# One MetaFormer block: depthwise convolution, then a quantised feed-forward network

A Trainium2 kernel in raw Bass, and a series of changes to it. Each change is traced through the code, then its result is given.

The kernel walks 448 chunks of eight image columns through a pipeline of steps, with the steady part in a loop of 56 steps. The scalar and vector engines normalise each chunk into `images`, the tensor engine convolves two images at a time with banded matrices that are first built and stored in `bands`, and the scalar engine writes the convolved channels back into `images`. Pool adds that result to a second copy of x in the seven-slot ring `xf`; the vector engine normalises and quantises the chunk, and the tensor engine runs both feed-forward products. Pool then issues a DMA that accumulates `y` into the `xf` slot, and the sync engine stores the slot to `out`. Every engine runs its own instruction stream, and counting semaphores order the streams.

## The reference

~~~python
import numpy as np
import jax
import jax.numpy as jnp
def _softmax(x, axis=-1):
    return jax.nn.softmax(x, axis=axis)
def _gelu(x):
    return jax.nn.gelu(x, approximate=True)
def _silu(x):
    return jax.nn.silu(x)
def _sigmoid(x):
    return jax.nn.sigmoid(x)
def _layernorm(x, axis=-1, eps=1e-5):
    m = jnp.mean(x, axis=axis, keepdims=True)
    v = jnp.var(x, axis=axis, keepdims=True)
    return (x - m) / jnp.sqrt(v + eps)
def _scatter_add(tgt, idx, src, axis=0):
    return tgt.at[idx].add(src)
def _segment_sum(src, seg, n):
    return jax.ops.segment_sum(src, seg, n)
kernel_name = 'mk_metaformer_d1_conv_nhwc96_1182cf'
def setup_inputs(seed: int = 0):
    np.random.seed(seed)
    _w = jnp.asarray
    def _rec_inputs():
        import jax
        import jax.numpy as jnp
        _gk = jax.random.key(seed)
        x = 0.0001108 + 1 * jax.random.normal(jax.random.fold_in(_gk, 1), (32, 112, 112, 96), jnp.float32)
        return x
    x = _rec_inputs()
    def _L0_conv_setup():
        import jax, jax.numpy as jnp
        import numpy as np
        CH = 96
        key = jax.random.key(seed)
        x = jax.random.normal(key, (32, 112, 112, CH), dtype=jnp.float32)
        base = jnp.array([[1.0, 0.0, -1.0], [0.0, 1.0, 0.0], [-1.0, 0.0, 1.0]], dtype=jnp.float32)
        kernel = jnp.tile(base[:, :, None, None], (1, 1, 1, CH))
        return {'x': x, 'kernel': kernel}
    _L0_conv_all = _L0_conv_setup()
    _L0_conv_in = {k: v for k, v in _L0_conv_all.items() if k in ('kernel', )}
    del _L0_conv_all
    def _L0_ffn_setup():
        import jax, jax.numpy as jnp
        import numpy as np
        def _float_quantize(x, exp_bits, man_bits):
            bias = 2 ** (exp_bits - 1) - 1
            _, e = jnp.frexp(x)
            e = e - 1
            e = jnp.maximum(e, 1 - bias)
            scale = jnp.exp2((e - man_bits).astype(x.dtype))
            q = jnp.round(x / scale) * scale
            max_val = jnp.asarray((2.0 - 2.0 ** (-man_bits)) * 2.0 ** bias, x.dtype)
            q = jnp.where(jnp.abs(q) > max_val, jnp.sign(q) * jnp.inf, q)
            return jnp.where(x == 0, jnp.zeros_like(x), q)
        EXP_MUL, MAN_MUL = (5, 2)
        EXP_ACC, MAN_ACC = (5, 10)
        q_mul = lambda x: _float_quantize(x, EXP_MUL, MAN_MUL)
        q_acc = lambda x: _float_quantize(x, EXP_ACC, MAN_ACC)
        def _qlinear(x, W, b):
            y = q_acc(jnp.einsum('bsk,nk->bsn', q_mul(x), q_mul(W)))
            return q_acc(y + q_mul(b))
        key = jax.random.key(seed)
        ks = jax.random.split(key, 5)
        n_embd, hidden = (96, 4 * 96)
        B, S = (16, 4096)
        s_in = 1.0 / np.sqrt(n_embd)
        s_h = 1.0 / np.sqrt(hidden)
        return {'x': jax.random.normal(ks[0], (B, S, n_embd), jnp.float32), 'W1': jax.random.normal(ks[1], (hidden, n_embd), jnp.float32) * s_in, 'b1': jax.random.normal(ks[2], (hidden,), jnp.float32) * s_in, 'W2': jax.random.normal(ks[3], (n_embd, hidden), jnp.float32) * s_h, 'b2': jax.random.normal(ks[4], (n_embd,), jnp.float32) * s_h}
    _L0_ffn_all = _L0_ffn_setup()
    _L0_ffn_in = {k: v for k, v in _L0_ffn_all.items() if k in ('W1', 'b1', 'W2', 'b2', )}
    del _L0_ffn_all
    return {
        "x": x,
        "L0_conv_kernel": _L0_conv_in["kernel"],
        "L0_ffn_W1": _L0_ffn_in["W1"],
        "L0_ffn_b1": _L0_ffn_in["b1"],
        "L0_ffn_W2": _L0_ffn_in["W2"],
        "L0_ffn_b2": _L0_ffn_in["b2"],
    }
def reference(x, L0_conv_kernel, L0_ffn_W1, L0_ffn_b1, L0_ffn_W2, L0_ffn_b2):
    import jax
    import jax.numpy as jnp
    def _L0_conv_ref(x, kernel):
        import jax, jax.numpy as jnp
        import numpy as np
        CH = 96
        y = jax.lax.conv_general_dilated(x, kernel, window_strides=(1, 1), padding='SAME', dimension_numbers=('NHWC', 'HWIO', 'NHWC'), feature_group_count=CH)
        return y + x
    def _L0_ffn_ref(x, W1, b1, W2, b2):
        import jax, jax.numpy as jnp
        import numpy as np
        def _float_quantize(x, exp_bits, man_bits):
            bias = 2 ** (exp_bits - 1) - 1
            _, e = jnp.frexp(x)
            e = e - 1
            e = jnp.maximum(e, 1 - bias)
            scale = jnp.exp2((e - man_bits).astype(x.dtype))
            q = jnp.round(x / scale) * scale
            max_val = jnp.asarray((2.0 - 2.0 ** (-man_bits)) * 2.0 ** bias, x.dtype)
            q = jnp.where(jnp.abs(q) > max_val, jnp.sign(q) * jnp.inf, q)
            return jnp.where(x == 0, jnp.zeros_like(x), q)
        EXP_MUL, MAN_MUL = (5, 2)
        EXP_ACC, MAN_ACC = (5, 10)
        q_mul = lambda x: _float_quantize(x, EXP_MUL, MAN_MUL)
        q_acc = lambda x: _float_quantize(x, EXP_ACC, MAN_ACC)
        def _qlinear(x, W, b):
            y = q_acc(jnp.einsum('bsk,nk->bsn', q_mul(x), q_mul(W)))
            return q_acc(y + q_mul(b))
        h = jax.nn.relu(_qlinear(x, W1, b1))
        y = _qlinear(h, W2, b2)
        return y
    def _gn(v, G=32, eps=1e-5):
        B_, H_, W_, C_ = v.shape
        g = v.reshape(B_, H_, W_, G, C_ // G)
        m = jnp.mean(g, axis=(1, 2, 4), keepdims=True)
        s = jnp.var(g, axis=(1, 2, 4), keepdims=True)
        return ((g - m) / jnp.sqrt(s + eps)).reshape(v.shape)
    def _ln_c(v, eps=1e-6):
        m = jnp.mean(v, axis=-1, keepdims=True)
        s = jnp.var(v, axis=-1, keepdims=True)
        return (v - m) / jnp.sqrt(s + eps)
    def _ln_t(v, eps=1e-5):
        m = jnp.mean(v, axis=-1, keepdims=True)
        s = jnp.var(v, axis=-1, keepdims=True)
        return (v - m) / jnp.sqrt(s + eps)
    def _to_tokens(v):
        B_, H_, W_, C_ = v.shape
        return v.reshape(B_, H_ * W_, C_)
    def _from_tokens(t, like):
        return t.reshape(like.shape)
    x = x + _L0_conv_ref(_ln_c(x), L0_conv_kernel)
    t = _to_tokens(x)
    t = t + _L0_ffn_ref(_ln_t(t), L0_ffn_W1, L0_ffn_b1, L0_ffn_W2, L0_ffn_b2)
    x = _from_tokens(t, x)
    return x
_drawn_inputs = setup_inputs
def setup_inputs(seed=0):
    import zlib
    import numpy as np
    out = dict(_drawn_inputs(seed))
    spreads = {}
    factors = {'L0_ffn_b2': 4.08}
    for name, (base, spread) in spreads.items():
        noise = np.random.default_rng([zlib.crc32(name.encode()), seed]).standard_normal(out[name].shape)
        drawn = base * np.exp(spread * noise) if base else spread * noise
        out[name] = jnp.asarray(drawn.astype(out[name].dtype))
    for name, factor in factors.items():
        out[name] = (out[name] * factor).astype(out[name].dtype)
    return out
~~~

## The kernel

This version passes the check below.

~~~python
from contextlib import ExitStack
import concourse.bass as bass
from concourse import mybir
F32 = mybir.dt.float32
F16 = mybir.dt.float16
BF16 = mybir.dt.bfloat16
F8 = mybir.dt.float8e5
I16 = mybir.dt.int16
U16 = mybir.dt.uint16
ALU = mybir.AluOpType
ACT = mybir.ActivationFunctionType
DY = 3
DX = 3
PAIR = 2
CG = 1
TAPS = PAIR * DX
IMGS = 2
CW = 8
HALF = CW // 2
BAND_RING = 3
NORM_RING = 2
FFN_RING = 7
ACT_COLS = 4
EPS_C = 1e-6
EPS_T = 1e-5
ROUND8 = 2.0 ** 31
def metaformer(nc, x, conv_kernel, w1, b1, w2, b2, bands, out):
    B, H, W, C = x.shape
    HID = w1.shape[0]
    P = 128
    J = HID // P
    CHUNKS = W // CW
    UNIT = IMGS * CHUNKS
    GROUPS = C // PAIR
    NB = C * DX
    TOK = CW * H
    assert W % CW == 0 and C % PAIR == 0 and HID % P == 0 and HALF * H <= 512 and PAIR * IMGS * W <= 512
    assert B % IMGS == 0 and 2 * GROUPS % BAND_RING == 0
    assert 2 * UNIT % NORM_RING == 0 and 2 * UNIT % FFN_RING == 0
    with ExitStack() as ctx:
        def sb(name, shape, dt):
            return ctx.enter_context(nc.sbuf_tensor(name, shape, dt))
        def ps(name, shape, dt=F32):
            return ctx.enter_context(nc.psum_tensor(name, shape, dt))
        def sem(name):
            return ctx.enter_context(nc.semaphore(name))
        images = sb("images", [H, 2, IMGS, C, W], F32)
        xf = sb("xf", [P, FFN_RING, CW, C], F32)
        xn = sb("xn", [H, NORM_RING, CW, C], F32)
        band_ring = sb("band_ring", [H, BAND_RING, TAPS, H], F32)
        hid = sb("hid", [P, 2, J * TOK + P - H], F16)
        xt = sb("xt", [P, 2, TOK // 2], U16)
        xq = sb("xq", [H, 2, HALF, P], BF16)
        y = sb("y", [H, 2, CW, C], F16)
        w1t = sb("w1t", [C, HID], F16)
        w2t = sb("w2t", [P, J, C], F16)
        b1q = sb("b1q", [P, J], F32)
        b2q = sb("b2q", [H, C], F16)
        ident = sb("ident", [P, P], BF16)
        stats = sb("stats", [H, 2, 2, CW, 3], F32)
        std = sb("std", [H, 2, 2, CW], F32)
        rstd = sb("rstd", [H, 2, 2, CW], F32)
        neg_mean = sb("neg_mean", [H, 2, CW], F32)
        eps = sb("eps", [H, 2], F32)
        unused = sb("unused", [H, 1], F32)
        conv_ps = ps("conv_ps", [P, 2, 512])
        hid_ps = ps("hid_ps", [P, 2, 2, 512])
        xt_ps = ps("xt_ps", [P, 1024], BF16)
        y_ps = ps("y_ps", [P, 512])
        xq_8 = xq[:, :, :, :].bitcast(F8).rearrange("p b v (c o) -> p b v c o", o=2)
        xt_8 = xt[:, :, :].bitcast(F8).rearrange("p b (v h o) -> p b v o h", v=HALF, o=2)
        STAGED_FROM = UNIT
        band_stage = images[:, 1, :, :, :].rearrange("p i c w -> p (i c w)")[:, 0:NB // 2 * H] \
            .rearrange("p (g n h) -> p g n h", g=GROUPS // 2, h=H)
        xf_flat = xf[:, :, :, :].rearrange("p r w c -> p (r w c)")
        free = [0]
        def staged(parts, n):
            a = xf_flat[0:parts, free[0]:free[0] + n]
            free[0] += n
            assert free[0] <= FFN_RING * CW * C
            return a
        ones = staged(H, 2 * H)
        PARTS = 3
        part_rows = [slice(32 * k, 32 * k + DY) for k in range(PARTS)]
        KP = 32 * (PARTS - 1) + DY
        shift = staged(KP, H).bitcast(BF16)
        is_centre = staged(KP, 1)
        taps_in = staged(KP, NB)
        taps = staged(KP, NB)
        part = staged(KP, NB).bitcast(BF16)[:, 0:NB]
        taps_16 = staged(KP, NB).bitcast(BF16)[:, 0:NB]
        w1f = staged(P, J * C).rearrange("p (j c) -> p j c", j=J)
        w2f = staged(C, HID)
        w_16 = staged(P, HID).bitcast(BF16)[:, 0:HID]
        w_8 = staged(P, HID).bitcast(F8)[:, 0:HID]
        b1_in = staged(P, J)
        b1_8 = staged(P, J).bitcast(F8)[:, 0:J]
        b2_in = staged(H, C)
        b2_8 = staged(H, C).bitcast(F8)[:, 0:C]
        SETUP_COLS = 2
        SETUPS = H // SETUP_COLS
        band_ps = [bank[0:H, 0:SETUP_COLS * NB // 2] for bank in (conv_ps[:, 0], conv_ps[:, 1], y_ps)]
        w1_in, w2_in, small_in, taps_sem = sem("w1_in"), sem("w2_in"), sem("small_in"), sem("taps_in")
        consts = sem("consts")
        prep = sem("prep")
        w_mm, w_copied = sem("w_mm"), sem("w_copied")
        band_mm = sem("band_mm")
        band_col = [sem("band_col_dve"), sem("band_col_act")]
        bands_out = [sem(f"bands_out{i}") for i in range(2)]
        xn_in = [sem(f"xn_in{i}") for i in range(NORM_RING)]
        xf_in = [sem(f"xf_in{i}") for i in range(FFN_RING)]
        x_out = [sem(f"x_out{i}") for i in range(FFN_RING)]
        band_in = [sem(f"band_in{i}") for i in range(BAND_RING)]
        conv_mm, conv_saved, with_conv = sem("conv_mm"), sem("conv_saved"), sem("with_conv")
        stats_done, std_done, rstd_done, neg_done = sem("stats_done"), sem("std_done"), sem("rstd_done"), sem("neg_done")
        normed = [sem("normed_act"), sem("normed_dve")]
        xq_done, xt_mm, xt_copied = sem("xq_done"), sem("xt_mm"), sem("xt_copied")
        hid_mm, hid_cast, hid_biased, hid_quant = sem("hid_mm"), sem("hid_cast"), sem("hid_biased"), sem("hid_quant")
        y_mm, y_cast, y_biased = sem("y_mm"), sem("y_cast"), sem("y_biased")
        summed = [sem(f"summed{i}") for i in range(2)]
        LOOP = 2 * UNIT
        FFN_AT = UNIT
        CONV_AT = -2
        NORM_AT = -UNIT - 2
        LOOP_AT = FFN_AT + 4
        TOTAL = B * CHUNKS
        LAST = max(0, (TOTAL + NORM_AT - 2 - LOOP_AT) // LOOP)
        END = FFN_AT + TOTAL + 4
        def ffn_in(t):
            return 0 <= t - FFN_AT < TOTAL
        def norm_in(t):
            return 0 <= t - NORM_AT < TOTAL
        def conv_channels(t):
            m, k = divmod(t - CONV_AT, UNIT)
            return range(C * k // UNIT, C * (k + 1) // UNIT) if 0 <= m < B // IMGS else range(0)
        def saved_in(t, lo, hi):
            return [ch // PAIR for ch in conv_channels(t)[lo:hi] if ch % PAIR == PAIR - 1]
        def wait(eng, s, n):
            if not (isinstance(n, int) and n <= 0):
                eng.wait_ge(s, n)
        def chunk_at(e):
            k = e % CHUNKS
            return (e // UNIT) % 2, e // CHUNKS % IMGS, slice(CW * k, CW * k + CW)
        def dma_count(r, e, ring, per=LOOP):
            return (per // ring) * 16 * r + 16 * (e // ring + 1)
        def run(eng, step):
            for c in range(NORM_AT - 1, LOOP_AT):
                step(0, c, c)
            if LAST:
                with eng.Fori(0, LAST) as r:
                    for c in range(LOOP_AT, LOOP_AT + LOOP):
                        step(r, c, c)
            for c in range(LOOP_AT, END - LOOP * LAST):
                step(LAST, c, LOOP * LAST + c)
        with nc.Block() as block:
            @block.gpsimd
            def _(pool):
                for i, v in enumerate((EPS_T, EPS_C)):
                    op = pool.memset(eps[:, i:i + 1], v)
                op.then_inc(consts, 1)
                pool.memset(ones, 1.0).then_inc(consts, 1)
                pool.memset(ident[:, :], 1.0).then_inc(consts, 1)
                pool.memset(shift, 0.0).then_inc(consts, 1)
                pool.memset(taps_16, 0.0).then_inc(consts, 1)
                pool.wait_ge(consts, 5)
                for k, rows in enumerate(part_rows):
                    if k:
                        pool.wait_ge(consts, 5 + 2 * k)
                    pool.affine_select(out=shift[rows, :], in_=ones[rows, :], pattern=[[1, 2 * H]],
                                       compare_op=ALU.is_equal, fill=0.0, base=-(H - 2),
                                       channel_multiplier=-1).then_inc(consts, 1)
                    pool.affine_select(out=is_centre[rows, :], in_=ones[rows, 0:1], pattern=[[1, 1]],
                                       compare_op=ALU.is_equal, fill=0.0, base=1,
                                       channel_multiplier=-1).then_inc(consts, 1)
                pool.wait_ge(consts, 11)
                pool.affine_select(out=ident[:, :], in_=ident[:, :], pattern=[[1, P]], compare_op=ALU.is_equal,
                                   fill=0.0, base=0, channel_multiplier=-1).then_inc(consts, 1)
                pool.memset(xq[:, :, :, C:P], 0.0).then_inc(consts, 1)
                pool.memset(hid[:, :, J * TOK:], 0.0).then_inc(consts, 1)
                def add_conv(r, c, t):
                    e = c + 2 - FFN_AT
                    b, i, cols = chunk_at(e)
                    if e % UNIT == 0:
                        wait(pool, conv_saved, GROUPS * (2 * r + e // UNIT + 1))
                    if ffn_in(t - 1):
                        wait(pool, hid_biased, J * (LOOP * r + c - FFN_AT))
                    pool.wait_ge(xf_in[e % FFN_RING], dma_count(r, e, FFN_RING))
                    x2 = xf[0:H, e % FFN_RING]
                    pool.tensor_tensor(x2, x2, images[:, b, i, :, cols].rearrange("p c w -> p w c"), ALU.add).then_inc(with_conv, 1)
                def add_ffn(r, c, t):
                    e = c - FFN_AT
                    wait(pool, y_biased, LOOP * r + e + 1)
                    if ffn_in(t + 2):
                        wait(pool, with_conv, LOOP * r + e + 5)
                        pool.tensor_tensor(unused[:, :], eps[:, 0:1], eps[:, 1:2], ALU.add)
                    pool.dma_start(xf[0:H, e % FFN_RING], y[:, c % 2], accum_op=ALU.add).then_inc(summed[e % 2], 16)
                def step(r, c, t):
                    if ffn_in(t + 2):
                        add_conv(r, c, t)
                    if ffn_in(t - 2):
                        add_ffn(r, c - 2, t)
                run(pool, step)
            @block.sync
            def _(sp):
                for rows in part_rows:
                    sp.dma_start(taps_in[rows, :].rearrange("p (d c) -> p d c", d=DX),
                                 conv_kernel.rearrange("y x i c -> y x (i c)")).then_inc(taps_sem, 16)
                sp.dma_start(w1f, w1.rearrange("(j p) c -> p j c", p=P)).then_inc(w1_in, 16)
                with nc.allow_non_contiguous_dma(reason="384 biases, once"):
                    sp.dma_start(b1_in[:, :], b1.rearrange("(j p) -> p j", p=P)).then_inc(small_in, 16)
                sp.dma_start(b2_in, b2.rearrange("(a c) -> a c", a=1).broadcast_to([H, C])).then_inc(small_in, 16)
                sp.dma_start(w2f, w2).then_inc(w2_in, 16)
                def chunk_of(dram, r, e):
                    n, cols = e // CHUNKS, chunk_at(e)[2]
                    if isinstance(r, int):
                        return dram[2 * IMGS * r + n, :, cols, :]
                    return dram[bass.ds(2 * IMGS * r + n, 1), :, cols, :].rearrange("b h w c -> (b h) w c")
                def step(r, c, t):
                    if norm_in(t + 1):
                        e = c + 1 - NORM_AT
                        for s in normed:
                            wait(sp, s, LOOP * r + e - NORM_RING + 1)
                        sp.dma_start(xn[:, e % NORM_RING], chunk_of(x, r, e)).then_inc(xn_in[e % NORM_RING], 16)
                    if ffn_in(t + 3):
                        e = c + 3 - FFN_AT
                        wait(sp, x_out[e % FFN_RING], dma_count(r, e - FFN_RING, FFN_RING))
                    if ffn_in(t - 3):
                        e = c - 3 - FFN_AT
                        wait(sp, summed[e % 2], 16 * (LOOP // 2 * r + e // 2 + 1))
                        sp.dma_start(chunk_of(out, r, e), xf[0:H, e % FFN_RING]).then_inc(x_out[e % FFN_RING], 16)
                    if ffn_in(t + 3):
                        e = c + 3 - FFN_AT
                        sp.dma_start(xf[0:H, e % FFN_RING], chunk_of(x, r, e)).then_inc(xf_in[e % FFN_RING], 16)
                    for ch in conv_channels(t + 1):
                        if ch % PAIR == 0:
                            n = GROUPS * ((c + 1 - CONV_AT) // UNIT) + ch // PAIR
                            wait(sp, conv_mm, 2 * GROUPS * r + n - BAND_RING + 1)
                            sp.dma_start(band_ring[:, n % BAND_RING], bands[ch // PAIR]) \
                                .then_inc(band_in[n % BAND_RING], 16)
                first = NORM_AT - 1
                for half in range(2):
                    for c in range(first, first + 2):
                        step(0, c, c)
                    first += 2
                    for s in band_col:
                        sp.wait_ge(s, SETUPS // 2 * (half + 1))
                    lo = GROUPS // 2 * half
                    sp.dma_start(bands[lo:lo + GROUPS // 2].rearrange("g h n k -> h g n k"), band_stage) \
                        .then_inc(bands_out[half], 16)
                for c in range(first, LOOP_AT):
                    if c == CONV_AT - 1:
                        for s in bands_out:
                            sp.wait_ge(s, 16)
                    step(0, c, c)
                if LAST:
                    with sp.Fori(0, LAST) as r:
                        for c in range(LOOP_AT, LOOP_AT + LOOP):
                            step(r, c, c)
                for c in range(LOOP_AT, END - LOOP * LAST):
                    step(LAST, c, LOOP * LAST + c)
                for i in range(FFN_RING):
                    sp.wait_ge(x_out[i], dma_count(0, TOTAL - 1 - (TOTAL - 1 - i) % FFN_RING, FFN_RING))
            @block.tensor
            def _(pe):
                pe.wait_ge(consts, 14)
                pe.wait_ge(prep, 2)
                for j in range(J):
                    mm = pe.matmul(hid_ps[0:C, 0, 0, P * j:P * j + P], w_16[:, C * j:C * j + C], ident[:, :],
                                   start=True, stop=True)
                mm.then_inc(w_mm, 1)
                pe.wait_ge(prep, 4)
                for j in range(J):
                    mm = pe.matmul(hid_ps[:, 1, 0, C * j:C * j + C], w_16[0:C, P * j:P * j + P], ident[0:C, 0:C],
                                   start=True, stop=True)
                mm.then_inc(w_mm, 1)
                pe.wait_ge(prep, 31)
                for n in range(2 * SETUPS):
                    half, i = divmod(n, SETUPS)
                    if n >= 3:
                        pe.wait_ge(band_col[(n - 3) % 2], (n - 3) // 2 + 1)
                    for a in range(SETUP_COLS):
                        h = SETUP_COLS * i + a
                        mm = pe.matmul(band_ps[n % 3][:, NB // 2 * a:NB // 2 * (a + 1)],
                                       shift[:, H - 1 - h:2 * H - 1 - h],
                                       taps_16[:, NB // 2 * half:NB // 2 * (half + 1)], start=True, stop=True)
                    mm.then_inc(band_mm, 1)
                pe.wait_ge(w_copied, 2)
                for s in band_col:
                    pe.wait_ge(s, SETUPS)
                def to_channels(r, c):
                    e = c - FFN_AT
                    wait(pe, xq_done, LOOP * r + e + 1)
                    wait(pe, xt_copied, LOOP * r + e)
                    for v in range(HALF):
                        mm = pe.matmul(xt_ps[:, H * v:H * v + H], xq[:, c % 2, v, :], ident[0:H, 0:H],
                                       start=True, stop=True, is_transpose=True)
                    mm.then_inc(xt_mm, 1)
                def ffn1_free(r, c, j):
                    if j == 0:
                        wait(pe, xt_copied, LOOP * r + c - FFN_AT + 1)
                    wait(pe, hid_cast, J * (LOOP * r + c - FFN_AT) + max(0, j - 1))
                def ffn1(r, c, j):
                    k = (J * (c - FFN_AT) + j) % 2
                    for u in range(2):
                        mm = pe.matmul(hid_ps[:, k, u, 0:HALF * H], w1t[:, P * j:P * j + P],
                                       xt_8[0:C, c % 2, HALF // 2 * u:HALF // 2 * (u + 1)], start=True, stop=True)
                    mm.then_inc(hid_mm, 1)
                def ffn2(r, c, u):
                    n = 2 * (LOOP * r + c - FFN_AT) + u
                    if u == 0:
                        wait(pe, hid_quant, LOOP * r + c - FFN_AT + 1)
                    wait(pe, y_cast, n)
                    for w in range(HALF):
                        tok = (HALF * u + w) * H
                        for j in range(J):
                            mm = pe.matmul(y_ps[:, C * w:C * w + C], hid[:, c % 2, TOK * j + tok:TOK * j + tok + P],
                                           w2t[:, j, :], start=(j == 0), stop=(j == J - 1))
                    mm.then_inc(y_mm, 1)
                def conv(r, c, ch, next_waits):
                    m = (c - CONV_AT) // UNIT
                    g, i = divmod(ch, PAIR)
                    n = GROUPS * m + g
                    if i == 0:
                        if g == 0:
                            for s in normed:
                                wait(pe, s, LOOP * r + UNIT * (m + 1))
                        wait(pe, conv_saved, 2 * GROUPS * r + n - 1)
                        pe.wait_ge(band_in[n % BAND_RING], dma_count(r, n, BAND_RING, 2 * GROUPS))
                    dst = conv_ps[0:H, n % 2, IMGS * W * i:IMGS * W * (i + 1)].rearrange("p (m w) -> p m w", m=IMGS)
                    for dx in (1, 0, 2):
                        if dx == 2 and next_waits:
                            next_waits()
                        lo, hi = max(0, 1 - dx), min(W, W + 1 - dx)
                        mm = pe.matmul(dst[:, :, lo:hi], band_ring[:, n % BAND_RING, PAIR * dx + i, :],
                                       images[:, m % 2, :, ch, lo + dx - 1:hi + dx - 1], start=(dx == 1),
                                       stop=(dx == 2), skip_group_check=True)
                    if i == PAIR - 1:
                        mm.then_inc(conv_mm, 1)
                def convs(r, c, t, lo, hi, next_waits=None):
                    chans = conv_channels(t)[lo:hi]
                    for ch in chans:
                        conv(r, c, ch, next_waits if ch == chans[-1] else None)
                    if next_waits and not len(chans):
                        next_waits()
                def step(r, c, t):
                    now, before = ffn_in(t), ffn_in(t - 1)
                    if now:
                        to_channels(r, c)
                    convs(r, c, t, 0, 1, (lambda: ffn1_free(r, c, 0)) if now else None)
                    if now:
                        ffn1(r, c, 0)
                        ffn1(r, c, 1)
                    convs(r, c, t, 1, 3, (lambda: ffn1_free(r, c, 2)) if now else None)
                    if now:
                        ffn1(r, c, 2)
                    if before:
                        ffn2(r, c - 1, 0)
                    convs(r, c, t, 3, C)
                    if before:
                        ffn2(r, c - 1, 1)
                run(pe, step)
            @block.scalar
            def _(act):
                act.wait_ge(w_mm, 1)
                nc.scalar.activation(w1t[:, :], hid_ps[0:C, 0, 0, 0:HID], ACT.Identity).then_inc(w_copied, 1)
                act.wait_ge(w_mm, 2)
                nc.scalar.activation(w2t[:, :, :], hid_ps[:, 1, 0, 0:J * C].rearrange("p (j c) -> p j c", j=J),
                                     ACT.Identity).then_inc(w_copied, 1)
                for n in range(1, 2 * SETUPS, 2):
                    i = n % SETUPS
                    act.wait_ge(band_mm, n + 1)
                    if n == SETUPS + 1:
                        act.wait_ge(bands_out[0], 16)
                    nc.scalar.activation(band_stage[:, :, :, SETUP_COLS * i:SETUP_COLS * (i + 1)],
                                         band_ps[n % 3].rearrange("p (h g n) -> p g n h", h=SETUP_COLS, n=TAPS),
                                         ACT.Identity).then_inc(band_col[1], 1)
                def copy_xt(r, c):
                    e = c - FFN_AT
                    wait(act, xt_mm, LOOP * r + e + 1)
                    nc.scalar.activation(xt[:, c % 2], xt_ps[:, 0:TOK // 2].bitcast(U16),
                                         ACT.Identity).then_inc(xt_copied, 1)
                def cast_hid(r, c, j):
                    k = (J * (c - FFN_AT) + j) % 2
                    wait(act, hid_mm, J * (LOOP * r + c - FFN_AT) + j + 1)
                    if j == 0:
                        wait(act, y_mm, 2 * (LOOP * r + c - FFN_AT) - 2)
                    nc.scalar.activation(hid[:, c % 2, TOK * j:TOK * (j + 1)].rearrange("p (u n) -> p u n", u=2),
                                         hid_ps[:, k, :, 0:HALF * H], ACT.Identity).then_inc(hid_cast, 1)
                def cast_y(r, c, u):
                    n = 2 * (LOOP * r + c - FFN_AT) + u
                    wait(act, y_mm, n + 1)
                    if u == 0:
                        wait(act, summed[(c - FFN_AT) % 2], dma_count(r, c - FFN_AT - 2, 2))
                    nc.scalar.activation(y[:, c % 2, HALF * u:HALF * u + HALF, :],
                                         y_ps[0:H, 0:HALF * C].rearrange("p (w c) -> p w c", c=C),
                                         ACT.Identity).then_inc(y_cast, 1)
                def normalise(r, c):
                    e = c - NORM_AT
                    b, i, cols = chunk_at(e)
                    wait(act, neg_done, LOOP * r + e + 1)
                    wait(act, with_conv, LOOP * r + e - LOOP + 1)
                    if e == STAGED_FROM:
                        for s in bands_out:
                            act.wait_ge(s, 16)
                    for w in range(ACT_COLS):
                        op = nc.scalar.activation(images[:, b, i, :, cols.start + w], xn[:, e % NORM_RING, w, :],
                                                  ACT.Identity, bias=neg_mean[:, c % 2, w:w + 1],
                                                  scale=rstd[:, c % 2, 1, w:w + 1])
                    op.then_inc(normed[0], 1)
                def save_conv(r, c, t, lo, hi):
                    m = (c - CONV_AT) // UNIT
                    for g in saved_in(t, lo, hi):
                        n = GROUPS * m + g
                        wait(act, conv_mm, 2 * GROUPS * r + n + 1)
                        nc.scalar.activation(
                            images[:, m % 2, :, PAIR * g:PAIR * (g + 1), :].rearrange("p i c w -> p c i w"),
                            conv_ps[0:H, n % 2, 0:PAIR * IMGS * W].rearrange("p (c i w) -> p c i w", c=PAIR,
                                                                             i=IMGS),
                            ACT.Identity).then_inc(conv_saved, 1)
                def deviation(r, c, t):
                    wait(act, stats_done, LOOP * r + c - NORM_AT + 1)
                    for i, there in enumerate((ffn_in(t + 1), norm_in(t))):
                        if there:
                            op = nc.scalar.activation(std[:, c % 2, i, :], stats[:, c % 2, i, :, 2], ACT.Sqrt,
                                                      bias=eps[:, i:i + 1], scale=1.0 / C)
                    op.then_inc(std_done, 1)
                def step(r, c, t):
                    now, before, norm = ffn_in(t), ffn_in(t - 1), norm_in(t)
                    if now:
                        copy_xt(r, c)
                    save_conv(r, c - 1, t - 1, 3, C)
                    if now:
                        cast_hid(r, c, 0)
                    if ffn_in(t + 1) or norm:
                        deviation(r, c, t)
                    save_conv(r, c, t, 0, 1)
                    if now:
                        cast_hid(r, c, 1)
                    save_conv(r, c, t, 1, 3)
                    if before:
                        cast_y(r, c - 1, 0)
                    if now:
                        cast_hid(r, c, 2)
                    if norm:
                        normalise(r, c)
                    if before:
                        cast_y(r, c - 1, 1)
                run(act, step)
            @block.vector
            def _(dve):
                dve.wait_ge(w1_in, 16)
                dve.tensor_copy(w_8[:, 0:J * C], w1f.rearrange("p j c -> p (j c)"),
                                saturate=False).then_inc(prep, 1)
                dve.wait_ge(prep, 1)
                dve.tensor_copy(w_16[:, 0:J * C], w_8[:, 0:J * C]).then_inc(prep, 1)
                dve.wait_ge(w_mm, 1)
                dve.wait_ge(w2_in, 16)
                dve.tensor_copy(w_8[0:C, :], w2f, saturate=False).then_inc(prep, 1)
                dve.wait_ge(prep, 3)
                dve.tensor_copy(w_16[0:C, :], w_8[0:C, :]).then_inc(prep, 1)
                dve.wait_ge(taps_sem, 16 * PARTS)
                dve.wait_ge(consts, 14)
                for rows in part_rows:
                    tv = taps[rows, :].rearrange("p (g d i) -> p d g i", d=DX, i=PAIR)
                    ti = taps_in[rows, :].rearrange("p (d g i) -> p d g i", d=DX, i=PAIR)
                    lo = GROUPS // 2
                    for d in range(DX):
                        for half in range(2):
                            gs = slice(lo * half, lo * (half + 1))
                            if d == 1:
                                op = dve.tensor_scalar(tv[:, d, gs], ti[:, d, gs], is_centre[rows, :], None, ALU.add)
                            else:
                                op = dve.tensor_copy(tv[:, d, gs], ti[:, d, gs])
                            op.then_inc(prep, 1)
                steps = 4 + 2 * DX * PARTS
                for k in range(PARTS):
                    dve.wait_ge(prep, steps)
                    for rows in part_rows[k:]:
                        dst = taps_16 if rows is part_rows[k] else part
                        dve.tensor_copy(dst[rows, :], taps[rows, :]).then_inc(prep, 1)
                        steps += 1
                    dve.wait_ge(prep, steps)
                    for rows in part_rows[k + 1:]:
                        dve.tensor_tensor(taps[rows, :], taps[rows, :], part[rows, :], ALU.subtract).then_inc(prep, 1)
                        steps += 1
                dve.wait_ge(small_in, 32)
                dve.tensor_copy(b1_8[:, :], b1_in[:, :], saturate=False).then_inc(prep, 1)
                dve.tensor_copy(b2_8, b2_in, saturate=False).then_inc(prep, 1)
                dve.wait_ge(prep, 33)
                dve.tensor_copy(b1q[:, :], b1_8[:, :]).then_inc(prep, 1)
                dve.tensor_copy(b2q[:, :], b2_8).then_inc(prep, 1)
                for n in range(0, 2 * SETUPS, 2):
                    i = n % SETUPS
                    dve.wait_ge(band_mm, n + 1)
                    if n == SETUPS:
                        dve.wait_ge(bands_out[0], 16)
                    dve.tensor_copy(band_stage[:, :, :, SETUP_COLS * i:SETUP_COLS * (i + 1)],
                                    band_ps[n % 3].rearrange("p (h g n) -> p g n h", h=SETUP_COLS, n=TAPS)) \
                        .then_inc(band_col[0], 1)
                def add_bias(r, c, j):
                    n = J * (LOOP * r + c - FFN_AT) + j
                    wait(dve, hid_cast, n + 1)
                    part_j = hid[:, c % 2, TOK * j:TOK * (j + 1)]
                    dve.tensor_scalar(part_j, part_j, b1q[:, j:j + 1], None, ALU.add).then_inc(hid_biased, 1)
                def quantise(r, c):
                    n = LOOP * r + c - FFN_AT
                    wait(dve, hid_biased, J * n + J)
                    bits = hid[:, c % 2, 0:J * TOK]
                    dve.tensor_scalar(bits.bitcast(U16), bits.bitcast(I16), ROUND8, -ROUND8, ALU.add,
                                      ALU.add).then_inc(hid_quant, 1)
                def moments(i, c, src):
                    for w in range(0, CW, 2):
                        op = dve.bn_stats(stats[:, c % 2, i, w:w + 2, :].rearrange("p w s -> p (w s)"),
                                          src[:, w:w + 2, :].rearrange("p w c -> p c w"))
                    return op
                def statistics(r, c, t):
                    if norm_in(t):
                        e = c - NORM_AT
                        wait(dve, normed[0], LOOP * r + e - 1)
                        wait(dve, normed[1], LOOP * r + e - 1)
                        dve.wait_ge(xn_in[e % NORM_RING], dma_count(r, e, NORM_RING))
                        op = moments(1, c, xn[:, e % NORM_RING])
                    if ffn_in(t + 1):
                        e = c + 1 - FFN_AT
                        wait(dve, with_conv, LOOP * r + e + 1)
                        wait(dve, xq_done, LOOP * r + e - 1)
                        op = moments(0, c, xf[0:H, e % FFN_RING])
                    op.then_inc(stats_done, 1)
                def add_y_bias(r, c):
                    wait(dve, y_cast, 2 * (LOOP * r + c - FFN_AT) + 2)
                    dve.tensor_tensor(y[:, c % 2], y[:, c % 2], b2q[:, :].unsqueeze(1).broadcast_to([H, CW, C]),
                                      ALU.add).then_inc(y_biased, 1)
                def invert(r, c, t):
                    k = LOOP * r + c - NORM_AT
                    if ffn_in(t + 1):
                        wait(dve, xt_mm, LOOP * r + c - FFN_AT)
                    wait(dve, std_done, k + 1)
                    there = [i for i, now in enumerate((ffn_in(t + 1), norm_in(t))) if now]
                    lo, hi = there[0], there[-1] + 1
                    dve.reciprocal(rstd[:, c % 2, lo:hi], std[:, c % 2, lo:hi]).then_inc(rstd_done, 1)
                    dve.wait_ge(rstd_done, k + 1)
                    if norm_in(t):
                        dve.scalar_tensor_tensor(out=neg_mean[:, c % 2, :], in0=stats[:, c % 2, 1, :, 1], scalar=-1.0,
                                                 in1=rstd[:, c % 2, 1, :], op0=ALU.mult, op1=ALU.mult) \
                            .then_inc(neg_done, 1)
                def scale(r, c):
                    e = c + 1 - FFN_AT
                    for w in range(CW):
                        op = dve.tensor_scalar(xq_8[:, (c + 1) % 2, w // 2, 0:C, w % 2], xf[0:H, e % FFN_RING, w, :],
                                               stats[:, c % 2, 0, w, 1:2], rstd[:, c % 2, 0, w:w + 1],
                                               ALU.subtract, ALU.mult, saturate=False)
                    op.then_inc(xq_done, 1)
                def normalise(r, c):
                    e = c - NORM_AT
                    b, i, cols = chunk_at(e)
                    wait(dve, with_conv, LOOP * r + e - LOOP + 1)
                    if e == STAGED_FROM:
                        for s in bands_out:
                            dve.wait_ge(s, 16)
                    for w in range(ACT_COLS, CW):
                        op = dve.tensor_scalar(images[:, b, i, :, cols.start + w], xn[:, e % NORM_RING, w, :],
                                               stats[:, c % 2, 1, w, 1:2], rstd[:, c % 2, 1, w:w + 1],
                                               ALU.subtract, ALU.mult)
                    op.then_inc(normed[1], 1)
                def step(r, c, t):
                    now, before, after, norm = ffn_in(t), ffn_in(t - 1), ffn_in(t + 1), norm_in(t)
                    if before:
                        add_bias(r, c - 1, 2)
                    if after or norm:
                        statistics(r, c, t)
                    if before:
                        quantise(r, c - 1)
                    if ffn_in(t - 2):
                        add_y_bias(r, c - 2)
                    if after or norm:
                        invert(r, c, t)
                    if after:
                        scale(r, c)
                    if norm:
                        normalise(r, c)
                    if now:
                        add_bias(r, c, 0)
                        add_bias(r, c, 1)
                run(dve, step)
_INS = ["x", "L0_conv_kernel", "L0_ffn_W1", "L0_ffn_b1", "L0_ffn_W2", "L0_ffn_b2"]
def kernel(**inputs):
    import numpy as np
    import concourse.bacc as bacc
    from concourse.bass_utils import run_bass_kernel_spmd
    nc = bacc.Bacc("TRN2", target_bir_lowering=False, num_devices=1,
                   dynamic_dma_scratch_size=1024)
    arrays, args = {}, []
    for name in _INS:
        a = np.ascontiguousarray(inputs[name])
        arrays[f"in_{name}"] = a
        args.append(nc.dram_tensor(f"in_{name}", a.shape, mybir.dt.from_np(a.dtype), kind="ExternalInput").ap())
    H, C = inputs["x"].shape[1], inputs["x"].shape[3]
    bands = nc.dram_tensor("bands", (C // CG // 2, H, TAPS * CG, H), F32, kind="Internal").ap()
    out = nc.dram_tensor("out", inputs["x"].shape, F32, kind="ExternalOutput").ap()
    metaformer(nc, *args, bands, out)
    r = run_bass_kernel_spmd(nc, [arrays], core_ids=[0])
    return r.results[0]["out"]
~~~

## The check

Each version is built for the chip and then run in the instruction-level simulator with its race detector on. The run must end, and the outputs must be finite and agree with the reference within bounds. A version can fail by a data race (a PSUM bank conflict among them), a semaphore race, a deadlock, NaN or inf, wrong values, a read of memory that it has not written, or a refusal by the build. The simulator fills memory that was never written with NaN and refuses most reads of bytes that still belong to an earlier tile.

## Change 1, to the kernel above

~~~diff
--- before.py
+++ after.py
@@ -20,7 +20,7 @@
 BAND_RING = 3
 NORM_RING = 2
 FFN_RING = 7
-ACT_COLS = 4
+ACT_COLS = 5
 EPS_C = 1e-6
 EPS_T = 1e-5
 ROUND8 = 2.0 ** 31
@@ -62,7 +62,6 @@
         rstd = sb("rstd", [H, 2, 2, CW], F32)
         neg_mean = sb("neg_mean", [H, 2, CW], F32)
         eps = sb("eps", [H, 2], F32)
-        unused = sb("unused", [H, 1], F32)
         conv_ps = ps("conv_ps", [P, 2, 512])
         hid_ps = ps("hid_ps", [P, 2, 2, 512])
         xt_ps = ps("xt_ps", [P, 1024], BF16)
@@ -177,28 +176,24 @@
                                    fill=0.0, base=0, channel_multiplier=-1).then_inc(consts, 1)
                 pool.memset(xq[:, :, :, C:P], 0.0).then_inc(consts, 1)
                 pool.memset(hid[:, :, J * TOK:], 0.0).then_inc(consts, 1)
-                def add_conv(r, c, t):
-                    e = c + 2 - FFN_AT
+                def add_conv(r, c):
+                    e = c - FFN_AT
                     b, i, cols = chunk_at(e)
                     if e % UNIT == 0:
                         wait(pool, conv_saved, GROUPS * (2 * r + e // UNIT + 1))
-                    if ffn_in(t - 1):
-                        wait(pool, hid_biased, J * (LOOP * r + c - FFN_AT))
                     pool.wait_ge(xf_in[e % FFN_RING], dma_count(r, e, FFN_RING))
                     x2 = xf[0:H, e % FFN_RING]
                     pool.tensor_tensor(x2, x2, images[:, b, i, :, cols].rearrange("p c w -> p w c"), ALU.add).then_inc(with_conv, 1)
-                def add_ffn(r, c, t):
+                def add_ffn(r, c):
                     e = c - FFN_AT
-                    wait(pool, y_biased, LOOP * r + e + 1)
-                    if ffn_in(t + 2):
-                        wait(pool, with_conv, LOOP * r + e + 5)
-                        pool.tensor_tensor(unused[:, :], eps[:, 0:1], eps[:, 1:2], ALU.add)
                     pool.dma_start(xf[0:H, e % FFN_RING], y[:, c % 2], accum_op=ALU.add).then_inc(summed[e % 2], 16)
                 def step(r, c, t):
+                    if ffn_in(t - 2):
+                        wait(pool, y_biased, LOOP * r + c - 2 - FFN_AT + 1)
                     if ffn_in(t + 2):
-                        add_conv(r, c, t)
+                        add_conv(r, c + 2)
                     if ffn_in(t - 2):
-                        add_ffn(r, c - 2, t)
+                        add_ffn(r, c - 2)
                 run(pool, step)
             @block.sync
             def _(sp):
~~~

The change gives the scalar engine's `normalise` a fifth column, drops `add_conv`'s `hid_biased` wait, moves the `y_biased` wait ahead of `add_conv`, and removes `add_ffn`'s `with_conv` wait and `unused` write. Two things are to be checked: whether each awaited `y_biased` count is reachable without the `with_conv` increment queued behind it, and whether `add_ffn`'s accumulating DMA is ordered after every conflicting access to its `xf` slot.

With the printed shapes `FFN_AT` is 28, `NORM_AT` is -30 and `LOOP` is 56. In step t Pool waits for `y_biased` at t-29, and the `add_conv` behind it raises `with_conv` to t-25. The awaited count comes from `add_y_bias(r, c - 2)` in the vector engine's step t. Ahead of it, `statistics` wants `with_conv` at t-26. Its `y_cast` count comes from the scalar engine's step t-1, whose `normalise` also wants t-26. Pool issued that add in step t-1. The vector engine's `normalise`, which wants t-25, stands behind `add_y_bias`, so no circle forms.

The DMA adds into the slot of chunk t-30, while the same step's `add_conv` writes chunk t-26, another slot of 7. Chunk t-30's own add precedes `statistics` through `with_conv`. The reads in `scale` precede `xq_done`, which leads through `xt_mm`, `hid_mm`, `hid_quant` and `y_cast` to `y_biased`. The Trainium skill's page "PSUM — Partial Sum Buffer" calls the GpSimd queue strict FIFO, so the earlier wait holds the DMA. The dropped `hid_biased` counts writes to `hid`, which `add_conv` does not touch; its waits for `xf_in` and `conv_saved` remain. Columns 0 to 4 and 5 to 7 still make eight, and `neg_mean` holds all eight.

Verdict: it passes the check.

Result: the version passed the check.

## Change 2, to the kernel above

~~~diff
--- before.py
+++ after.py
@@ -62,7 +62,7 @@
         rstd = sb("rstd", [H, 2, 2, CW], F32)
         neg_mean = sb("neg_mean", [H, 2, CW], F32)
         eps = sb("eps", [H, 2], F32)
-        unused = sb("unused", [H, 1], F32)
+        unused = sb("unused", [H, 4], F32)
         conv_ps = ps("conv_ps", [P, 2, 512])
         hid_ps = ps("hid_ps", [P, 2, 2, 512])
         xt_ps = ps("xt_ps", [P, 1024], BF16)
@@ -189,10 +189,10 @@
                     pool.tensor_tensor(x2, x2, images[:, b, i, :, cols].rearrange("p c w -> p w c"), ALU.add).then_inc(with_conv, 1)
                 def add_ffn(r, c, t):
                     e = c - FFN_AT
-                    wait(pool, y_biased, LOOP * r + e + 1)
                     if ffn_in(t + 2):
                         wait(pool, with_conv, LOOP * r + e + 5)
-                        pool.tensor_tensor(unused[:, :], eps[:, 0:1], eps[:, 1:2], ALU.add)
+                    wait(pool, y_biased, LOOP * r + e + 1)
+                    pool.tensor_tensor(unused[:, c % 4:c % 4 + 1], eps[:, 0:1], eps[:, 1:2], ALU.add)
                     pool.dma_start(xf[0:H, e % FFN_RING], y[:, c % 2], accum_op=ALU.add).then_inc(summed[e % 2], 16)
                 def step(r, c, t):
                     if ffn_in(t + 2):
~~~

The change widens `unused` to four columns, puts the `with_conv` wait before the `y_biased` wait, and makes `add_ffn` write column `c % 4` on every call, after both. Two things are to be checked: whether each write to a column of `unused` is ordered after the previous write to it, final steps included, and whether the accumulating DMA still follows the accesses to `y` and `xf` it depends on.

`TOTAL` is 448, so `add_conv` runs last in step 473, for chunk 447, while `add_ffn` runs through step 477. Up to step 473, `wait(pool, with_conv, LOOP * r + e + 5)` covers the add of the same step, which stands behind all earlier steps' writes. Step 473 then writes column 3 (`c` is 135). Steps 474 to 476 write columns 0 to 2, last written in steps 470 to 472, before that add. Step 477 has `c` 139: column 3 again.

Only `y_biased` at 448 guards this write. It reaches back to `with_conv` at 448, the add just before step 473's write, and that write increments nothing. The `summed` counts behind `y_cast` report transfers; the Trainium skill's "GPSIMD Engine Reference" says consecutive Pool instructions are no barrier between the cores. No wait orders the two writes, a data race. A chip would not be harmed, since nothing reads `unused`.

The `y_biased` wait still precedes the DMA in every call, and it follows `add_y_bias` on `y` and the chunk's reads of `xf`. That place holds.

Verdict: it fails with a data race.

Result: the version failed with a data race.

~~~text
RaceCondition: Single-core race (core 0)
WRITE(unused) without proper synchronization with prior op WRITE(unused) which is Pool instruction #1355, but this WRITE is only synchronized with Pool instructions through #1354.
Prior Instruction I-1503 :  PL TensorTensor wait:S[y_biased]>=444 out=[dt.float32@unused_set+3:[[4, 112], [1, 1]]] in=[dt.float32@eps_set:[[2, 112], [1, 1]], dt.float32@eps_set+1:[[2, 112], [1, 1]]] op=AluOpType.add 
Current Instruction I-1515 :  PL TensorTensor wait:S[y_biased]>=448 out=[dt.float32@unused_set+3:[[4, 112], [1, 1]]] in=[dt.float32@eps_set:[[2, 112], [1, 1]], dt.float32@eps_set+1:[[2, 112], [1, 1]]] op=AluOpType.add 
~~~

## Change 3, to the kernel above

~~~diff
--- before.py
+++ after.py
@@ -187,18 +187,16 @@
                     pool.wait_ge(xf_in[e % FFN_RING], dma_count(r, e, FFN_RING))
                     x2 = xf[0:H, e % FFN_RING]
                     pool.tensor_tensor(x2, x2, images[:, b, i, :, cols].rearrange("p c w -> p w c"), ALU.add).then_inc(with_conv, 1)
-                def add_ffn(r, c, t):
+                def add_ffn(r, c):
                     e = c - FFN_AT
                     wait(pool, y_biased, LOOP * r + e + 1)
-                    if ffn_in(t + 2):
-                        wait(pool, with_conv, LOOP * r + e + 5)
-                        pool.tensor_tensor(unused[:, :], eps[:, 0:1], eps[:, 1:2], ALU.add)
+                    pool.tensor_tensor(unused[:, :], eps[:, 0:1], eps[:, 1:2], ALU.add)
                     pool.dma_start(xf[0:H, e % FFN_RING], y[:, c % 2], accum_op=ALU.add).then_inc(summed[e % 2], 16)
                 def step(r, c, t):
                     if ffn_in(t + 2):
                         add_conv(r, c, t)
                     if ffn_in(t - 2):
-                        add_ffn(r, c - 2, t)
+                        add_ffn(r, c - 2)
                 run(pool, step)
             @block.sync
             def _(sp):
~~~

The change removes the `with_conv` wait from `add_ffn` and makes its write to `unused` unconditional, after the `y_biased` wait and before the accumulating DMA. Two things are to be checked: whether consecutive writes to the single column of `unused` are ordered against each other in all steps, and whether the `y_biased` wait alone orders the DMA after every conflicting access to its `xf` slot.

`add_ffn` first runs in step 30, for chunk 0, and again in step 31, for chunk 1. Both calls write the one column of `unused`, and neither write carries an increment. Step 31's write is held by `y_biased` at 2, which `add_y_bias` reaches in the vector engine's step 31. Ahead of it `statistics` waits for `with_conv` at 5, chunk 4's add. Pool issued that add in step 30, before the first write to `unused`. Nothing awaited lies behind that write: step 31's own add raises `with_conv` to 6, but Pool does not wait for it, and `cast_y` for chunk 1 waits for no `summed` count.

The Trainium skill's "GPSIMD Engine Reference" says consecutive Pool instructions are no barrier between the cores, and no wait orders these two writes. The second write races with the first. Nothing reads `unused`, so a chip would not be harmed; only the check's rule is broken.

For the DMA, `y_biased` at e+1 follows `xq_done` for chunk e, hence `scale`, `moments` and that chunk's `add_conv` on the slot. That place holds.

Verdict: it fails with a data race.

Result: the version failed with a data race.

~~~text
RaceCondition: Single-core race (core 0)
WRITE(unused) without proper synchronization with prior op WRITE(unused) which is Pool instruction #26, but this WRITE is only synchronized with Pool instructions through #25.
Prior Instruction I-85 :  PL TensorTensor wait:S[y_biased]>=1 out=[dt.float32@unused_set:[[1, 112], [1, 1]]] in=[dt.float32@eps_set:[[2, 112], [1, 1]], dt.float32@eps_set+1:[[2, 112], [1, 1]]] op=AluOpType.add 
Current Instruction I-91 :  PL TensorTensor wait:S[y_biased]>=2 out=[dt.float32@unused_set:[[1, 112], [1, 1]]] in=[dt.float32@eps_set:[[2, 112], [1, 1]], dt.float32@eps_set+1:[[2, 112], [1, 1]]] op=AluOpType.add 
~~~
